# A change to a kernel

A Trainium2 kernel in raw Bass. Each change is traced through the code before it is run; then its result is given, and at the end why.

## The inputs

The reference program's inputs, by name, type and shape:

~~~text
L0_attn_x: float32 [4, 1024, 256]
L0_attn_wq: float32 [256, 256]
L0_attn_bq: float32 [256]
L0_attn_wk: float32 [256, 256]
L0_attn_bk: float32 [256]
L0_attn_wv: float32 [256, 256]
L0_attn_bv: float32 [256]
L0_attn_wo: float32 [256, 256]
L0_attn_bo: float32 [256]
L0_ffn_sg_w: float32 [512, 256]
L0_ffn_su_w: float32 [512, 256]
L0_ffn_sd_w: float32 [256, 512]
L0_ffn_router_w: float32 [8, 256]
L0_ffn_routing_bias: float32 [8]
L0_ffn_wg: float32 [8, 512, 256]
L0_ffn_wu: float32 [8, 512, 256]
L0_ffn_wd: float32 [8, 256, 512]
L1_attn_Wq: float32 [256, 256]
L1_attn_bq: float32 [256]
L1_attn_Wk: float32 [256, 64]
L1_attn_bk: float32 [64]
L1_attn_Wv: float32 [256, 64]
L1_attn_bv: float32 [64]
L1_attn_Wo: float32 [256, 256]
L1_attn_bo: float32 [256]
L1_ffn_gate_w: float32 [8, 256]
L1_ffn_W1: float32 [8, 384, 256]
L1_ffn_W2: float32 [8, 256, 192]
L1_ffn_Ws1: float32 [768, 256]
L1_ffn_Ws2: float32 [256, 384]
~~~

## The kernel

This version passes the check below. Parts that the changes do not touch are left out, as marked.

~~~python
import concourse.bass as bass
from concourse import mybir
from contextlib import ExitStack, contextmanager
F32 = mybir.dt.float32
F32R = mybir.dt.float32r
BF16 = mybir.dt.bfloat16
I32 = mybir.dt.int32
ALU = mybir.AluOpType
ACT = mybir.ActivationFunctionType
AX = mybir.AxisListType
P = 128
B, N, D = 4, 1024, 256
T = B * N // P
TB = N // P
KD = D // P
EPS = 1e-5
HEADS, DH = 16, 16
HPB = P // DH
# ... lines 19 to 22 left out
def ge(eng, sem, value):
    if not (isinstance(value, int) and value <= 0):
        eng.wait_ge(sem, value)
def tiles(eng, n, unroll, step):
    for u in range(unroll):
        step(u, u)
    if n > unroll:
        with eng.Fori(1, n // unroll) as k:
            for u in range(unroll):
                step(k * unroll + u, u)
class Core:
    def __init__(self, nc, ctx):
# ... lines 35 to 37 left out
        self.xt = self.y[:, :, :].bitcast(F16).rearrange("p t (a k q) -> p t a k q", a=2, k=KD)
        self.mean_var = ctx.enter_context(nc.sbuf_tensor("mean_var", [P, T, 2], F32))
        self.rstd = ctx.enter_context(nc.sbuf_tensor("rstd", [P, T], F32))
# ... lines 41 to 43 left out
class Phase:
# ... lines 45 to 50 left out
    def sb(self, name, shape, dt=F32):
        return self.ctx.enter_context(self.nc.sbuf_tensor(f"{self.name}_{name}", shape, dt))
    def ps(self, banks=1):
        first, self.next_bank = self.next_bank, self.next_bank + banks
        return self.psum[:, first * 512:(first + banks) * 512]
# ... lines 56 to 109 left out
def x_statistics(core, x_dram, w_dram, w_high, w_low):
    nc = core.nc
    with Phase(nc, "in") as ph:
        stats = Stats(ph, "x")
        given = ph.sb("w_given", [P, KD, 3 * D])
        x_in = [ph.sem(f"x_in{b}") for b in range(B)]
# ... lines 116 to 118 left out
        with ph.block() as block:
            @block.sync
            def _(sp):
                sp.dma_start(core.x[:, 0:TB, :], x_dram[0, :, :, :]).then_inc(x_in[0], 16)
                for k in range(KD):
                    sp.dma_start(given[:, k, :], w_dram[k * P:(k + 1) * P, :]).then_inc(w_in[k], 16)
                for b in range(1, B):
                    sp.dma_start(core.x[:, b * TB:(b + 1) * TB, :], x_dram[b, :, :, :]).then_inc(x_in[b], 16)
# ... lines 127 to 132 left out
            def _(dve):
                for b in range(B):
                    at = slice(b * TB, (b + 1) * TB)
                    dve.wait_ge(x_in[b], 16)
                    for i in range(b * TB, (b + 1) * TB):
                        nc.vector.bn_stats(stats.halves[:, i, :], core.x[:, i, :]).then_inc(x_stats, 1)
                    dve.wait_ge(x_stats, (b + 1) * TB)
                    stats.aggregate(dve, b * TB, TB, b, core.mean_var[:, at, 0], 0.5)
# ... lines 141 to 146 left out
            def _(pool):
                for b in range(B):
                    at = slice(b * TB, (b + 1) * TB)
                    stats.rstd(pool, core.rstd[:, at], b * TB, TB, b, core.minus_half[:, at], eps_added, rstd_done)
                pool.wait_ge(rstd_done, B)
# ... lines 152 to 171 left out
class BiasRows:
# ... lines 173 to 184 left out
    def sync_load(self, sp):
        sp.dma_start(self.given[:, :], self.row.to_broadcast([2, self.width])).then_inc(self.given_in, 16)
# ... lines 187 to 209 left out
OUT_SCALE = 16.0 * 64.0
def projected_residual(core, name, wo_dram, bias_row, shared, o_dram=None):
# ... lines 212 to 219 left out
    with Phase(nc, name) as ph:
# ... lines 221 to 227 left out
        bias = BiasRows(ph, bias_row, D, 2, OUT_SCALE)
        BANKS = 4 if o_dram is None else 2
        turn_ps = [ph.ps() for j in range(BANKS)]
        out_ps = [ph.ps() for j in range(BANKS)]
        if o_dram is not None:
            open_ps = [ph.ps(2) for j in range(2)]
            o_in = [[ph.sb(f"o_in{j}{kv}", [P, 4 * P]) for kv in range(NKV)] for j in range(2)]
            recip = [ph.sb(f"recip{j}", [P, 2 * HEADS]) for j in range(2)]
# ... lines 236 to 241 left out
        def pair(tile, p):
            return tile[:, 2 * p:2 * p + 2, :]
        def halves_of(ps):
            return ps[:, :].rearrange("p (t d) -> p t d", t=2)
        with ph.block() as block:
            @block.sync
            def _(sp):
                if o_dram is not None:
                    for u in range(2 * B):
# ... lines 251 to 253 left out
                        if u == 0:
                            weights.sync_load(sp)
                            bias.sync_load(sp)
                else:
                    weights.sync_load(sp)
                    bias.sync_load(sp)
            @block.gpsimd
            def _(pool):
                bias.gpsimd_ones()
# ... lines 263 to 276 left out
            def _(pe):
# ... lines 278 to 286 left out
                def turn(p):
                    if o_dram is not None:
                        pe.wait_ge(normalised, p + 1)
                    ge(pe, low, p - BANKS + 1)
                    for t in range(2):
                        for k in range(KD):
                            at = (t * KD + k) * P
                            last = nc.tensor.transpose(turn_ps[p % BANKS][:, at:at + P],
                                                       core.y[:, 2 * p + t, k * P:(k + 1) * P], core.ident[:, :])
                    last.then_inc(turned, 1)
                def project(p):
# ... lines 298 to 300 left out
                    nc.tensor.matmul(out[:, :], bias.ones[:, 0:P], bias.rows[:, :, :].rearrange("r t d -> r (t d)"),
                                     start=True, stop=False)
                    for t in range(2):
                        n = 0
                        for k in range(KD):
                            for at, wt in ((at_high, wo_high), (at_high, wo_low), (at_low, wo_high)):
                                n += 1
                                last = nc.tensor.matmul(out[:, t * D:(t + 1) * D], at[p % 4][:, t, k, :], wt[:, k, :],
# ... lines 309 to 313 left out
                for p in range(LEAD + 1):
                    turn(p)
# ... lines 316 to 318 left out
                bias.tensor_ready(pe)
                for p in range(PAIRS):
                    project(p)
                    if p + LEAD + 1 < PAIRS:
                        turn(p + LEAD + 1)
# ... lines 324 to 326 left out
            def _(act):
# ... lines 328 to 332 left out
                def keep(p):
                    act.wait_ge(projected, p + 1)
                    nc.scalar.activation(pair(core.y, p), halves_of(out_ps[p % BANKS]), ACT.Copy, scale=1.0 / OUT_SCALE)\
                        .then_inc(kept, 1)
                def scale(p):
                    act.wait_ge(shifted, next(n for n, (a, b) in enumerate(GROUPS_OF) if p < b) + 1)
                    for i in (2 * p, 2 * p + 1):
                        nc.scalar.activation(core.y[:, i, :], core.y[:, i, :], ACT.Identity,
                                             bias=shift_y[:, i:i + 1], scale=rstd_y[:, i:i + 1]).then_inc(scaled, 1)
# ... lines 342 to 346 left out
                bias.scalar_round(act)
# ... lines 348 to 359 left out
            def _(dve):
                def normalise(p):
                    dve.wait_ge(opened, p + 1)
                    heads = open_ps[p % 2][:, :].rearrange("p (h c) -> p h c", c=32)
                    nc.vector.reciprocal(recip[p % 2][:, :], heads[:, :, DH]).then_inc(recip_done, 1)
                    dve.wait_ge(recip_done, p + 1)
                    nc.vector.tensor_tensor(pair(core.y, p).rearrange("p t (h d) -> p (t h) d", d=DH),
                                            heads[:, :, 0:DH],
                                            recip[p % 2][:, :].unsqueeze(2).to_broadcast([P, 2 * HEADS, DH]),
# ... lines 369 to 399 left out
                def add(p):
                    dve.wait_ge(scaled, 2 * p + 2)
                    nc.vector.tensor_tensor(pair(core.x, p), pair(core.y, p), pair(core.x, p), ALU.add)\
# ... lines 403 to 419 left out
                bias.vector_rows(dve, core.ident)
# ... lines 421 to 445 left out
def linear_attention(core, qkv_high, qkv_low, bias_q_col, bias_kv_row, zero_drams, coming):
    nc = core.nc
    G = 4
    GROUPS_B = TB // G
    with Phase(nc, "la") as ph:
        xhat = [ph.sb(f"xhat{j}", [P, D]) for j in range(2)]
        xt_high = [ph.sb(f"xt_high{h}", [P, KD, G * P], F32R) for h in range(GROUPS_B)]
        xt_low = [ph.sb(f"xt_low{h}", [P, KD, G * P], F32R) for h in range(GROUPS_B)]
        kv_lin = [ph.sb(f"kv_lin{j}", [P, 2 * KD, P + 1]) for j in range(2)]
        k_exp = [ph.sb(f"k_exp{j}", [P, KD, P]) for j in range(2)]
        k_relu = [ph.sb(f"k_relu{j}", [P, KD, P]) for j in range(2)]
        k_map = [ph.sb(f"k_map{j}", [P, KD, P]) for j in range(2)]
# ... lines 458 to 477 stand in the diff
                                    "z_done", "y_done")}
# ... lines 479 to 496 stand in the diff
                sp.dma_start(bias_q[:, :], bias_q_col).then_inc(s["bias_in"], 16)
                sp.dma_start(bias_kv[:, :], bias_kv_row.to_broadcast([P, 2 * D])).then_inc(s["bias_in"], 16)
                for q in range(CHUNKS):
                    sp.wait_ge(s["numbered"], q + 1)
                    for zero_dram in zero_drams:
                        flat = zero_dram.rearrange("j p d -> (j p) d").rearrange("(p r) d -> p r d", p=P)
                        sp.dma_start(flat[:, q * BLANK_TILES:(q + 1) * BLANK_TILES, :], blank[q % 2][:, :, :])\
                            .then_inc(zeros_out[q % 2], 16)
                coming.sync_load(sp)
            @block.gpsimd
            def _(pool):
                for j in range(2):
                    nc.gpsimd.memset(kv_lin[j][:, :, P:P + 1], 1.0).then_inc(s["ones_set"], 1)
                nc.gpsimd.memset(head_mask[:, :], 1.0).then_inc(s["masks"], 1)
                nc.gpsimd.memset(zcol_mask[:, :], 1.0).then_inc(s["masks"], 1)
                done = 2
                for m, pattern in ((head_mask, [[DH, HPB], [0, DH]]), (zcol_mask, [[DH, HPB]])):
                    view = m[:, :].rearrange("p (h c) -> p h c", c=DH) if m is head_mask else m[:, :]
# ... lines 515 to 519 left out
                    nc.gpsimd.affine_select(out=view, in_=view, compare_op=ALU.is_ge, fill=0.0, base=DH - 1,
# ... lines 521 to 525 left out
                for q in range(CHUNKS):
                    ge(pool, zeros_out[q % 2], q // 2 * 32)
                    nc.gpsimd.iota(blank[q % 2][:, :, D].bitcast(I32), pattern=[[1, BLANK_TILES]],
                                   base=2 * B * N + q * BLANK_TILES, channel_multiplier=SLOT_TILES)\
                        .then_inc(s["numbered"], 1)
            @block.vector
            def _(dve):
# ... lines 533 to 540 left out
                def low(i, w):
                    dve.wait_ge(s["high"], i + 1)
                    h, u = w // G % GROUPS_B, w % G
# ... lines 544 to 554 left out
                                            bias_kv[:, :].rearrange("p (k c) -> p k c", c=P), ALU.add)\
                        .then_inc(s["linear"], 1)
                def map_k(i, j):
                    dve.wait_ge(s["expd"], i + 1)
                    dve.wait_ge(s["relud"], i + 1)
                    ge(dve, s["summed"], i - 1)
                    nc.vector.scalar_tensor_tensor(out=k_map[j][:, :, :], in0=k_exp[j][:, :, :], scalar=1.0,
                                                   in1=k_relu[j][:, :, :], op0=ALU.min, op1=ALU.add)\
                        .then_inc(s["k_done"], 1)
# ... lines 564 to 595 stand in the diff
                        low(i + 2, w + 2)
                    if real(i + 3):
                        norm(i + 3, 1 - j)
                    if real(i):
                        add_bias(i, j)
# ... lines 601 to 616 stand in the diff
                def high(i, w):
# ... lines 618 to 629 stand in the diff
                    nc.scalar.activation(k_exp[j][:, :, :], kv_lin[j][:, 0:KD, 0:P], ACT.Exp).then_inc(s["expd"], 1)
                    nc.scalar.activation(k_relu[j][:, :, :], kv_lin[j][:, 0:KD, 0:P], ACT.Relu)\
                        .then_inc(s["relud"], 1)
# ... lines 633 to 655 stand in the diff
                    pe.wait_ge(s["xhat_done"], i + 1)
                    ge(pe, s["low"], i - 1)
                    for k in range(KD):
                        last = nc.tensor.transpose(turn_ps[j][:, k * P:(k + 1) * P], xhat[j][:, k * P:(k + 1) * P],
                                                   core.ident[:, :])
                    last.then_inc(s["turned"], 1)
                def project_kv(i, w):
                    pe.wait_ge(s["low"], i + 1)
                    ge(pe, s["linear"], i - 1)
                    n = 0
                    h, u = w // G, w % G
                    for k in range(KD):
                        for xt, wt in ((xt_high, qkv_high), (xt_low, qkv_high), (xt_high, qkv_low)):
                            n += 1
                            last = nc.tensor.matmul(kv_proj_ps[w % 2][:, :], xt[h][:, k, u * P:(u + 1) * P],
                                                    wt[:, k, D:3 * D], start=(n == 1), stop=(n == 3 * KD))
# ... lines 672 to 683 stand in the diff
                    pe.wait_ge(s["k_done"], i + 1)
                    if first:
                        ge(pe, s["kv_done"], batches_before * KD)
                    for k in range(KD):
                        last = nc.tensor.matmul(kv_sum[:, k, :], k_map[j][:, k, :], kv_lin[j][:, KD + k, :],
# ... lines 689 to 703 stand in the diff
                    if real(i + 2):
                        turn(i + 2, j)
                    if real(i):
# ... lines 707 to 720 stand in the diff
        self.nc, self.rstd = ph.nc, rstd
        self.halves = ph.sb(f"{name}_halves", [P, T, 6])
        self.spread, self.var, self.shift = (ph.sb(f"{name}_{n}", [P, T]) for n in ("spread", "var", "shift"))
        self.counted, self.summed, self.var_done, self.rstd_done, self.shift_done = (
            ph.sem(f"{name}_{n}") for n in ("counted", "summed", "var_done", "rstd_done", "shift_done"))
    def count(self, i, source):
        self.nc.vector.bn_stats(self.halves[:, i, :], source[:, i, :]).then_inc(self.counted, 1)
    def sums(self, dve, n, first, last):
        nc, at = self.nc, slice(first, last)
# ... lines 730 to 744 left out
        nc, at = self.nc, slice(first, last)
# ... lines 746 to 751 left out
class AttentionInputs:
    def __init__(self, ph, q_dram, k_dram):
        self.q_dram, self.k_dram = q_dram, k_dram
        self.q_stack = [ph.sb(f"q_stack{h}", [P, HEADS, N // 2], F16) for h in range(2)]
# ... lines 756 to 759 left out
    def load_q(self, sp, b, h, kv):
        heads = slice(kv * GROUPS, (kv + 1) * GROUPS)
        for side in self.SIDES:
            for r, part in enumerate((0, 0, 1)):
                sp.dma_start(self.q_stack[h][side + r * DH:side + (r + 1) * DH, heads, :],
                             self.q_dram[part, kv * GROUPS * DH:(kv + 1) * GROUPS * DH,
                                         bass.ds(b * N + h * (N // 2), N // 2)]
                             .rearrange("(h d) t -> d h t", d=DH)).then_inc(self.q_in[h][kv], 16)
    def load_k(self, sp, dst, sems, b, kv):
        for side in self.SIDES:
            for r, part in enumerate((0, 1, 0)):
                sp.dma_start(dst[side + r * DH:side + (r + 1) * DH, kv, :],
                             self.k_dram[part, kv * DH:(kv + 1) * DH, bass.ds(b * N, N)]).then_inc(sems[kv], 16)
    def load_first(self, sp):
        for kv in range(NKV):
            self.load_k(sp, self.k_max, self.kmax_in, 0, kv)
            self.load_q(sp, 0, 0, kv)
class QKV:
    WIDTHS = (P, P, NKV * DH)
# ... lines 779 to 781 left out
def gathered_residual(core, name, y_rows, qkv=None, out_dram=None):
    nc = core.nc
    PAIRS = T // 2
    G = 4
# ... lines 786 to 789 left out
    VD = NKV * DH
    by_choice = y_rows[0:2 * B * N, :].rearrange("(c t p) d -> p c t d", c=2, p=P)
    with Phase(nc, name) as ph:
# ... lines 793 to 797 left out
        if qkv is not None:
# ... lines 799 to 805 left out
            bias = BiasRows(ph, qkv.bias_qk_row, 2 * P + VD, 1, W_SCALE)
            bias_v = ph.sb("bias_v", [P, VD])
            turn_ps = [ph.ps() for j in range(2)]
            q_ps = [[ph.ps() for m in range(2)] for j in range(2)]
            k_ps = ph.ps()
            v_ps = ph.ps()
# ... lines 812 to 816 left out
            def projected_ps(g, m):
                return (q_ps[g % 2][m] if m < 2 else k_ps)[0:QKV.WIDTHS[m], :]
# ... lines 819 to 821 left out
        def pair(tile, p):
# ... lines 823 to 827 left out
        with ph.block() as block:
            @block.sync
            def _(sp):
# ... lines 831 to 844 left out
                def store_out(g):
                    sp.wait_ge(x_ready, 2 * g + 2)
                    first = g * G % TB
                    sp.dma_start(out_dram[g * G // TB, :, first:first + G, :], core.x[:, g * G:(g + 1) * G, :])\
# ... lines 849 to 851 left out
                if qkv is not None:
                    weights.sync_load(sp)
                    bias.sync_load(sp)
                    sp.dma_start(bias_v[:, :], qkv.bias_v_row.to_broadcast([P, VD])).then_inc(v_bias_in, 16)
# ... lines 856 to 873 left out
            def _(pool):
                if qkv is not None:
                    nc.gpsimd.memset(qkv.v_all[:, :, :, DH:32], 0.0).then_inc(v_cleared, 1)
                    bias.gpsimd_ones()
                    pool.wait_ge(v_cleared, 1)
                    nc.gpsimd.memset(qkv.v_all[:, :, :, DH:DH + 1], 1.0).then_inc(v_cleared, 1)
# ... lines 880 to 888 left out
            def _(pe):
                if qkv is None:
                    return
                def turn(p):
                    pe.wait_ge(xhat_done, 2 * p + 2)
                    ge(pe, low, p - 1)
                    for t in range(2):
                        for k in range(KD):
                            at = (t * KD + k) * P
                            last = nc.tensor.transpose(turn_ps[p % 2][:, at:at + P],
                                                       xhat[p % 4][:, t, k * P:(k + 1) * P], core.ident[:, :])
                    last.then_inc(turned, 1)
                def project(g):
                    pe.wait_ge(low, 2 * g + 2)
                    j = g % 2
                    for m, width in enumerate(QKV.WIDTHS):
                        ge(pe, low_kept, 3 * (g - 2) + m + 1 if m < 2 else 3 * (g - 1) + m + 1)
                        cols, out = slice(m * P, m * P + width), projected_ps(g, m)
                        nc.tensor.matmul(out, bias.rows[:, 0, cols], bias.ones[:, :], start=True, stop=False)
                        n = 0
                        for k in range(KD):
                            for wt, xt in ((weights.high, xt_high), (weights.low, xt_high), (weights.high, xt_low)):
                                n += 1
                                last = nc.tensor.matmul(out, wt[:, k, cols], xt[j][:, k, :], start=False,
# ... lines 913 to 915 left out
                    for u in range(G):
                        n = 0
                        for k in range(KD):
                            for xt, wt in ((xt_high, weights.high), (xt_high, weights.low), (xt_low, weights.high)):
                                n += 1
                                last = nc.tensor.matmul(v_ps[:, u * VD:(u + 1) * VD],
                                                        xt[j][:, k, u * P:(u + 1) * P],
                                                        wt[:, k, 2 * P + VD:2 * P + 2 * VD],
# ... lines 924 to 926 left out
                bias.tensor_ready(pe)
                for g in range(NG):
                    for p in pairs_of(g):
                        turn(p)
                    project(g)
            @block.scalar
            def _(act):
                def scale(g):
                    act.wait_ge(y_norm.shift_done, g + 1)
                    for i in tiles_of(g):
                        nc.scalar.activation(core.y[:, i, :], core.y[:, i, :], ACT.Identity,
                                             bias=y_norm.shift[:, i:i + 1], scale=rstd_y[:, i:i + 1])\
                            .then_inc(scaled, 1)
                def normalise(g):
                    act.wait_ge(x_norm.shift_done, g + 1)
                    for p in pairs_of(g):
                        ge(act, turned, p - 3)
                        for t in range(2):
                            i = 2 * p + t
                            nc.scalar.activation(xhat[p % 4][:, t, :], core.x[:, i, :], ACT.Identity,
                                                 bias=x_norm.shift[:, i:i + 1], scale=core.rstd[:, i:i + 1])\
# ... lines 948 to 961 left out
                if qkv is not None:
                    weights.scalar_high(act)
                    bias.scalar_round(act)
# ... lines 965 to 979 left out
            def _(dve):
                def add_first(p):
                    dve.wait_ge(came[p % HELD], p // HELD * 32 + 32)
                    nc.vector.tensor_tensor(pair(core.y, p), got[p % HELD][:, 0, :, :], pair(core.y, p), ALU.add)\
                        .then_inc(first_added, 1)
                def add_second(p):
                    dve.wait_ge(first_added, p + 1)
                    nc.vector.tensor_tensor(pair(core.y, p), got[p % HELD][:, 1, :, :], pair(core.y, p), ALU.add)\
                        .then_inc(added, 1)
                def add(p):
                    dve.wait_ge(scaled, 2 * p + 2)
                    nc.vector.tensor_tensor(pair(core.x, p), pair(core.y, p), pair(core.x, p), ALU.add)\
# ... lines 992 to 1009 left out
                def keep_v(g):
# ... lines 1011 to 1014 left out
                    nc.vector.scalar_tensor_tensor(
                        out=qkv.v_all[:, g * G:(g + 1) * G, :, 0:DH],
                        in0=v_ps[:, 0:G * VD].rearrange("p (t h d) -> p t h d", t=G, d=DH), scalar=1.0 / W_SCALE,
                        in1=bias_v[:, :].rearrange("p (h d) -> p h d", d=DH).unsqueeze(1)
                        .to_broadcast([P, G, NKV, DH]), op0=ALU.mult, op1=ALU.add).then_inc(v_kept, 1)
                for g in range(NG + DRAIN):
                    if g == 1 and qkv is not None:
                        weights.vector_low(dve)
                        bias.vector_rows(dve, core.ident)
# ... lines 1024 to 1050 left out
def softmax_attention(core, inputs, v_all, o_dram, coming):
# ... lines 1052 to 1056 left out
    ROWS = 3 * DH
    SIDES = (0, 64)
    UNITS = 2 * B
# ... lines 1060 to 1071 left out
    with Phase(nc, "sa") as ph:
# ... lines 1073 to 1079 left out
        st_ps = [ph.ps() for j in range(3)]
        mx_ps = [ph.ps(2) for j in range(2)]
        o_ps = ph.ps()
# ... lines 1083 to 1093 left out
        with ph.block() as block:
            @block.gpsimd
            def _(pool):
# ... lines 1097 to 1115 left out
                for n in range(BLOCKS + 2):
# ... lines 1117 to 1119 left out
                    if n >= 2:
                        store_o(n - 2)
                        b, h, kv = place(n - 2)
                        if h == 1 and b + 1 < B:
# ... lines 1124 to 1127 left out
            def _(sp):
# ... lines 1129 to 1137 left out
                def after_scores(n):
                    b, h, kv = place(n)
                    if b + 1 < B:
# ... lines 1141 to 1144 left out
                def after_maxima(n):
                    b, h, kv = place(n)
                    if h == 1 and b + 1 < B:
# ... lines 1148 to 1162 left out
            def _(pe):
# ... lines 1164 to 1207 left out
                def score(step, g):
                    n, kt = step // KT, step % KT
                    b, h, kv = place(n)
                    at = GROUPS * step + g
                    rows = slice(SIDES[g % 2], SIDES[g % 2] + ROWS + 1)
                    if g == 0 and kt == 0:
                        pe.wait_ge(max_in[n % 2], MAX_IN * (n // 2 + 1))
                        if h == 0:
                            pe.wait_ge(kmain_in[kv], (b + 1) * 96)
                    ge(pe, s["expd"], bank_free(at))
                    nc.tensor.matmul(st_ps[bank_of(at)][:, :], k_main[rows, kv, kt * P:(kt + 1) * P],
                                     q_stack[h][rows, kv * GROUPS + g, :], start=True, stop=True)\
                        .then_inc(s["scored"], 1)
# ... lines 1221 to 1225 left out
                for step in range(BLOCKS * KT):
# ... lines 1227 to 1232 left out
                    for g in range(GROUPS):
# ... lines 1234 to 1239 left out
                        score(step, g)
# ... lines 1241 to 1246 left out
            def _(act):
# ... lines 1248 to 1256 left out
                def exponential(step, g):
# ... lines 1258 to 1263 left out
                    nc.scalar.activation(probs[at % 16][:, :], st_ps[bank_of(at)][:, :], ACT.Exp,
# ... lines 1265 to 1281 left out
E = 8
# ... lines 1283 to 1285 left out
W_SCALE = 64.0
H_SCALE = 16.0
class Weights:
# ... lines 1289 to 1296 left out
        at = half * self.UP + k * 2 * self.F
        return self.all[:, e, at + first:at + last]
    def down(self, half, e, k):
        at = 2 * self.UP + half * self.DOWN + k * D
# ... lines 1301 to 1303 left out
    def part_source(self, up_dram, down_dram, e, u):
        if u < 2:
            return up_dram[e, u * P:(u + 1) * P, :].unsqueeze(1)
# ... lines 1307 to 1310 left out
        at = half * self.UP + u * 2 * self.F if u < 2 else 2 * self.UP + half * self.DOWN + (u - 2) * cols
# ... lines 1312 to 1322 left out
class SharedGiven:
    def __init__(self, ph, F, up_dram, down_dram, router_dram):
        KF = -(-F // P)
        rows, self.rows = F // KF, (P, P, F // KF, P)
        self.sources = (up_dram[0, 0:P, :].unsqueeze(1), up_dram[0, P:2 * P, :].unsqueeze(1),
# ... lines 1328 to 1330 left out
        self.at = [slice(sum(sizes[:n]), sum(sizes[:n + 1])) for n in range(4)]
# ... lines 1332 to 1361 left out
def shared_expert(core, name, w, x_rows, r, w_next, next_dram, filled):
# ... lines 1363 to 1369 left out
    with Phase(nc, name) as ph:
# ... lines 1371 to 1374 left out
        lin_ps = [ph.ps() for j in range(2)]
        gate_ps = [ph.ps() for j in range(2)]
        y_ps = [ph.ps() for j in range(2)]
        s = {k: ph.sem(k) for k in ("x_ready", "x_again", "tail_set", "gated", "lined", "silu_done",
                                    "hidden_done", "h_high", "h_low", "downed", "y_done")}
# ... lines 1380 to 1386 left out
        def real(i):
            return not isinstance(i, int) or 0 <= i < n
        def slots(eng, slot):
            def turn(k):
                for u in range(UNROLL):
                    slot(k, u)
            for k in range(TURNS):
                turn(k)
            slot(TURNS, 0)
            slot(TURNS, 1)
        with ph.block() as block:
# ... lines 1398 to 1406 left out
            def _(pool):
# ... lines 1408 to 1410 left out
                for i in range(n):
# ... lines 1412 to 1415 left out
                    for c in range(2):
                        if c == 1:
                            pool.wait_ge(s["x_again"], i + 1)
                        pool.indirect_dma_start(flat_rows,
                                                bass.IndirectOffsetOnAxis(ap=r.slots[:, i, c:c + 1], axis=0),
# ... lines 1421 to 1425 left out
            def _(act):
# ... lines 1427 to 1444 left out
                def slot(k, u):
                    i, j = k * UNROLL + u, u % 2
                    if real(i):
                        silu(i, j)
                        cut_high(k, u)
                    if real(i + 2):
                        again(i + 2)
                    if real(i):
                        hidden_high(i, j)
                again(0)
                again(1)
                slots(act, slot)
            @block.vector
            def _(dve):
# ... lines 1459 to 1477 left out
                def finish(i, j):
                    dve.wait_ge(s["downed"], i + 1)
                    nc.vector.tensor_scalar(core.y[:, i, :], y_ps[j][:, 0:D], 1.0 / (H_SCALE * W_SCALE), None, ALU.mult)\
                        .then_inc(s["y_done"], 1)
# ... lines 1482 to 1486 left out
                def slot(k, u):
                    i, j = k * UNROLL + u, u % 2
                    if real(i - 2):
                        finish(i - 2, j)
                    if real(i + 3):
                        norm(i + 3)
                    if real(i):
                        cut_low(k, u)
                    if real(i):
                        multiply(i, j)
                    if real(i):
                        hidden_low(i, j)
                for i in range(3):
                    norm(i)
                slots(dve, slot)
                dve.wait_ge(s["y_done"], n)
            @block.tensor
            def _(pe):
# ... lines 1505 to 1511 left out
                def up(out, i, column):
                    for f in range(KF):
                        at = column + f * P
                        last = three(out[:, f * P:(f + 1) * P], lambda a, k: w.up(a, 0, k, at, at + P),
                                     lambda b, k: core.xt[:, i, b, k, :], KD)
                    return last
                def down(i, j):
                    pe.wait_ge(s["h_low"], i + 1)
                    ge(pe, s["y_done"], i - 1)
                    three(y_ps[j][:, 0:D], lambda a, k: ht[j][a][:, k * P:(k + 1) * P],
                          lambda b, k: w.down(b, 0, k), KF).then_inc(s["downed"], 1)
                def slot(k, u):
                    i, j = k * UNROLL + u, u % 2
                    if real(i):
                        ge(pe, s["silu_done"], i - 1)
                        up(gate_ps[j], i, F).then_inc(s["gated"], 1)
                        ge(pe, s["hidden_done"], i - 1)
                        up(lin_ps[j], i, 0).then_inc(s["lined"], 1)
                    if real(i - 1):
                        down(i - 1, 1 - j)
                slots(pe, slot)
def routed_experts(core, name, w, x_rows, y_rows, expert_of, space):
# ... lines 1534 to 1539 left out
    with Phase(nc, name) as ph:
# ... lines 1541 to 1544 left out
        xt = [[ph.sb(f"xt_{x}{j}", [P, KD, P], F16) for x in ("high", "low")] for j in range(2)]
# ... lines 1546 to 1549 left out
        xt_ps = [ph.ps() for j in range(2)]
        lin_ps = [ph.ps() for j in range(2)]
# ... lines 1552 to 1560 left out
        with ph.block() as block:
# ... lines 1562 to 1569 left out
            def _(pool):
                nc.clear_and_free_semaphores(ended)
                for i in range(n):
                    pool.wait_ge(s["y_done"], i + 1)
# ... lines 1574 to 1605 left out
            def _(dve):
# ... lines 1607 to 1623 left out
                def finish(i, j):
# ... lines 1625 to 1627 left out
                    nc.vector.tensor_scalar(y_sb[j][:, :], y_ps[j][:, 0:D], x_in[i % ROWS_HELD][:, D + 1:D + 2],
                                            1.0 / (H_SCALE * W_SCALE), ALU.mult, ALU.mult)\
                        .then_inc(s["y_done"], 1)
# ... lines 1631 to 1643 left out
                dve.wait_ge(s["y_done"], n)
            @block.tensor
            def _(pe):
# ... lines 1647 to 1654 left out
                def turn(i, j):
                    pe.wait_ge(x_loaded[i % ROWS_HELD], i // ROWS_HELD * 16 + 16)
                    ge(pe, s["xt_low"], i - 1)
                    for k in range(KD):
                        last = nc.tensor.transpose(xt_ps[j][:, k * P:(k + 1) * P], x_in[i % ROWS_HELD][:, k * P:(k + 1) * P],
                                                   core.ident[:, :])
                    last.then_inc(s["x_turned"], 1)
# ... lines 1662 to 1713 left out
        self.slots = ph.sb("slots", [P, T, 2], I32)
# ... lines 1715 to 1718 left out
def route(core, name, r, normalise, top, index):
    nc = core.nc
    with Phase(nc, name) as ph:
# ... lines 1722 to 1726 left out
        before = ph.sb("before", [P, P])
# ... lines 1728 to 1734 left out
        slot = ph.sb("slot", [P, T, E])
# ... lines 1736 to 1748 left out
        with ph.block() as block:
            @block.gpsimd
            def _(pool):
# ... lines 1752 to 1757 left out
                nc.gpsimd.iota(r.row_of, pattern=[[P, T], [B * N, 2]], base=0, channel_multiplier=1).then_inc(masks, 1)
# ... lines 1759 to 1762 left out
            def _(pe):
                pe.wait_ge(masks, 6)
                pe.wait_ge(both_done, 1)
                flat = both[:, :, :].rearrange("p t e -> p (t e)")
                nc.tensor.matmul(rank_ps[:, 0:T * E], before[:, :], flat, start=True, stop=True)
                nc.tensor.matmul(total_ps[:, 0:T * E], ones[:, :], flat, start=True, stop=True).then_inc(counted, 1)
            @block.scalar
            def _(act):
                act.wait_ge(exp_ready, 1)
                nc.scalar.activation(expd[:, :, :], shifted[:, :, :], ACT.Exp).then_inc(exp_done, 1)
# ... lines 1773 to 1840 left out
def router_logits(core, name, router, bias_row, top, index):
    nc = core.nc
    G = 2
    NG = T // G
    ROUND = 4
    xt = core.xt
    with Phase(nc, name) as ph:
        bias = ph.sb("bias", [P, E])
# ... lines 1849 to 1857 left out
        with ph.block() as block:
            @block.sync
            def _(sp):
                if bias_row is not None:
                    sp.dma_start(bias[:, :], bias_row.to_broadcast([P, E])).then_inc(s["bias_in"], 16)
            @block.tensor
            def _(pe):
                def turn(g):
                    pe.wait_ge(s["xhat_done"], g * G + G)
                    ge(pe, s["low"], g - 1)
                    for u in range(G):
                        for k in range(KD):
                            at = u * KD + k
                            last = nc.tensor.transpose(turn_ps[g % 2][:, at * P:(at + 1) * P],
                                                       xhat[g % 2][:, u, k * P:(k + 1) * P], core.ident[:, :])
                    last.then_inc(s["turned"], 1)
# ... lines 1874 to 1962 left out
        core = Core(nc, ctx)
# ... lines 1964 to 2036 left out
~~~

## The check

Each version is built for the chip and then run in the instruction-level simulator with its race detector on. The run must end, and the outputs must be finite and agree with the reference within bounds. A version can fail by a data race, a semaphore race, a deadlock, NaN or inf, wrong values, a read of memory that it has not written, or a refusal by the build. The simulator fills memory that was never written with NaN and refuses most reads of bytes that still belong to an earlier tile.

## Change 1, to the kernel above

~~~diff
--- before.py
+++ after.py
@@ -458,20 +458,21 @@
         q_exp = [ph.sb(f"q_exp{m}", [P, G * P]) for m in range(KD)]
         q_relu = [ph.sb(f"q_relu{m}", [P, G * P]) for m in range(KD)]
         qT = [ph.sb(f"qT{h}", [P, KD, G * P]) for h in range(GROUPS_B)]
-        kv = ph.sb("kv", [P, KD, P + HPB])
+        kv = [ph.sb(f"kv{j}", [P, KD, P + HPB]) for j in range(2)]
         head_mask = ph.sb("head_mask", [P, P])
         zcol_mask = ph.sb("zcol_mask", [P, HPB])
-        z = [ph.sb(f"z{j}", [P, HEADS]) for j in range(2)]
+        z = [ph.sb(f"z{j}", [P, 2, KD, HPB]) for j in range(2)]
         bias_q = ph.sb("bias_q", [P, KD])
         bias_kv = ph.sb("bias_kv", [P, 2 * D])
         blank = [ph.sb(f"blank{j}", [P, BLANK_TILES, ROW]) for j in range(2)]
         turn_ps = [ph.ps() for j in range(2)]
         kv_proj_ps = [ph.ps() for j in range(2)]
-        q_ps = [ph.ps() for m in range(KD)]
+        q_ps = ph.ps()
         kv_ps = ph.ps()
-        num_ps = ph.ps()
+        num_ps = ph.ps(2)
         kv_sum = kv_ps[:, 0:KD * (P + 1)].rearrange("p (k c) -> p k c", k=KD)
-        num = num_ps[:, 0:KD * (P + HPB)].rearrange("p (k c) -> p k c", k=KD)
+        num = num_ps[:, :].rearrange("p (t c) -> p t c", t=2)[:, :, 0:KD * (P + HPB)]\
+            .rearrange("p t (k c) -> p t k c", k=KD)
         s = {n: ph.sem(n) for n in ("bias_in", "ones_set", "zeroed", "masks", "xhat_done", "turned",
                                     "high", "low", "projected", "linear", "expd", "relud", "k_done", "summed",
                                     "numbered", "kv_done", "q_projected", "q_expd", "q_relud", "q_done", "numer", "z_eps",
@@ -479,18 +480,15 @@
         zeros_out = [ph.sem(f"zeros_out{j}") for j in range(2)]
         CHUNKS = SLOT_TILES // BLANK_TILES
         def real(i):
-            return not isinstance(i, int) or 0 <= i < T
+            return 0 <= i < T
         def queries_before(b, w):
             return b * GROUPS_B + w // G - 1, (w // G - 1) % GROUPS_B
-        def slots(eng, slot):
-            def turn(b):
-                for w in range(TB):
-                    slot(b, w)
-            turn(0)
-            with eng.Fori(1, B - 1) as b:
-                turn(b)
-            turn(B - 1)
-            turn(B)
+        def slots(slot):
+            for at in range(T + TB + 2):
+                slot(*divmod(at, TB))
+        def pair_at(b, w):
+            pair = (b * TB + w - TB - 2) // 2
+            return pair if w % 2 == 0 and 0 <= pair < T // 2 else None
         with ph.block() as block:
             @block.sync
             def _(sp):
@@ -564,32 +562,36 @@
                 def map_q(g, h, m):
                     dve.wait_ge(s["q_expd"], g * KD + (m + 1))
                     dve.wait_ge(s["q_relud"], g * KD + (m + 1))
-                    ge(dve, s["numer"], g * G - G)
+                    ge(dve, s["numer"], (g - 1) * (G // 2))
                     nc.vector.scalar_tensor_tensor(out=qT[h][:, m, :], in0=q_exp[m][:, :], scalar=1.0,
                                                    in1=q_relu[m][:, :], op0=ALU.min, op1=ALU.add)\
                         .then_inc(s["q_done"], 1)
                 def keep_kv(b):
                     dve.wait_ge(s["summed"], b * TB + TB)
-                    ge(dve, s["numer"], b * TB)
+                    ge(dve, s["numer"], (b - 1) * (TB // 2))
                     for k in range(KD):
-                        nc.vector.tensor_tensor(kv[:, k, 0:P], kv_sum[:, k, 0:P], head_mask[:, :], ALU.mult)
-                        nc.vector.tensor_scalar(kv[:, k, P:P + HPB], zcol_mask[:, :], kv_sum[:, k, P:P + 1], None,
+                        nc.vector.tensor_tensor(kv[b % 2][:, k, 0:P], kv_sum[:, k, 0:P], head_mask[:, :], ALU.mult)
+                        nc.vector.tensor_scalar(kv[b % 2][:, k, P:P + HPB], zcol_mask[:, :], kv_sum[:, k, P:P + 1], None,
                                                 ALU.mult).then_inc(s["kv_done"], 1)
-                def scores(i, j):
-                    dve.wait_ge(s["numer"], i + 1)
-                    zj = z[j][:, :].rearrange("p (k h) -> p k h", k=KD)
-                    nc.vector.tensor_scalar(zj, num[:, :, P:P + HPB], 1e-6, None, ALU.add).then_inc(s["z_eps"], 1)
-                    dve.wait_ge(s["z_eps"], i + 1)
-                    nc.vector.reciprocal(z[j][:, :], z[j][:, :]).then_inc(s["z_done"], 1)
-                    dve.wait_ge(s["z_done"], i + 1)
+                def denominators(n):
+                    dve.wait_ge(s["numer"], n + 1)
+                    zn = z[n % 2][:, :, :, :]
+                    nc.vector.tensor_scalar(zn, num[:, :, :, P:P + HPB], 1e-6, None, ALU.add).then_inc(s["z_eps"], 1)
+                    dve.wait_ge(s["z_eps"], n + 1)
+                    flat = zn.rearrange("p t k h -> p (t k h)")
+                    nc.vector.reciprocal(flat, flat).then_inc(s["z_done"], 1)
+                def scores(n):
+                    dve.wait_ge(s["z_done"], n + 1)
                     for k in range(KD):
                         last = nc.vector.tensor_tensor(
-                            core.y[:, i, k * P:(k + 1) * P].rearrange("p (h c) -> p h c", c=DH),
-                            num[:, k, 0:P].rearrange("p (h c) -> p h c", c=DH),
-                            z[j][:, k * HPB:(k + 1) * HPB].unsqueeze(2).to_broadcast([P, HPB, DH]), ALU.mult)
+                            core.y[:, 2 * n:2 * n + 2, k * P:(k + 1) * P].rearrange("p t (h c) -> p t h c", c=DH),
+                            num[:, :, k, 0:P].rearrange("p t (h c) -> p t h c", c=DH),
+                            z[n % 2][:, :, k, :].unsqueeze(3).to_broadcast([P, 2, HPB, DH]), ALU.mult)
                     last.then_inc(s["y_done"], 1)
                 def slot(b, w):
                     i, j = b * TB + w, w % 2
+                    if w == 1 and 1 <= b <= B:
+                        keep_kv(b - 1)
                     if real(i - 1):
                         map_k(i - 1, 1 - j)
                     if real(i + 2):
@@ -601,16 +603,16 @@
                     g, h = queries_before(b, w)
                     if w % G >= 2 and real(g * G):
                         map_q(g, h, w % G - 2)
-                    if w == 0 and real(i - 1):
-                        keep_kv(b - 1)
-                    if real(i - TB):
-                        scores(i - TB, j)
+                    if pair_at(b, w) is not None:
+                        denominators(pair_at(b, w))
+                    if w % 2 == 1 and pair_at(b, w - 1) is not None:
+                        scores(pair_at(b, w - 1))
                 norm(0, 0)
                 norm(1, 1)
                 low(0, 0)
                 norm(2, 0)
                 low(1, 1)
-                slots(dve, slot)
+                slots(slot)
             @block.scalar
             def _(act):
                 act.wait_ge(s["bias_in"], 32)
@@ -618,12 +620,10 @@
                     act.wait_ge(s["turned"], i + 1)
                     h, u = w // G % GROUPS_B, w % G
                     if u == 0:
-                        group = i // G if isinstance(i, int) else queries_of["group"]
-                        ge(act, s["q_projected"], group * KD - KD)
+                        ge(act, s["q_projected"], (i // G - 1) * KD)
                     nc.scalar.activation(xt_high[h][:, :, u * P:(u + 1) * P],
                                          turn_ps[w % 2][:, 0:D].rearrange("p (k t) -> p k t", k=KD), ACT.Copy)\
                         .then_inc(s["high"], 1)
-                queries_of = {}
                 def parts_k(i, j):
                     act.wait_ge(s["linear"], i + 1)
                     ge(act, s["k_done"], i - 1)
@@ -633,23 +633,24 @@
                 def parts_q(g, m):
                     act.wait_ge(s["q_projected"], g * KD + (m + 1))
                     ge(act, s["q_done"], g * KD + (m - 1))
-                    nc.scalar.activation(q_exp[m][:, :], q_ps[m][:, :], ACT.Exp, bias=bias_q[:, m:m + 1])\
+                    nc.scalar.activation(q_exp[m][:, :], q_ps[:, :], ACT.Exp, bias=bias_q[:, m:m + 1])\
                         .then_inc(s["q_expd"], 1)
-                    nc.scalar.activation(q_relu[m][:, :], q_ps[m][:, :], ACT.Relu, bias=bias_q[:, m:m + 1])\
+                    nc.scalar.activation(q_relu[m][:, :], q_ps[:, :], ACT.Relu, bias=bias_q[:, m:m + 1])\
                         .then_inc(s["q_relud"], 1)
                 def slot(b, w):
                     i, j = b * TB + w, w % 2
-                    queries_of["group"] = b * GROUPS_B + (w + 2) // G
+                    g, h = queries_before(b, w)
+                    if w % G == 1 and real(g * G):
+                        parts_q(g, 0)
                     if real(i + 2):
                         high(i + 2, w + 2)
                     if real(i):
                         parts_k(i, j)
-                    g, h = queries_before(b, w)
-                    if w % G in (1, 2) and real(g * G):
-                        parts_q(g, w % G - 1)
+                    if w % G == 2 and real(g * G):
+                        parts_q(g, 1)
                 high(0, 0)
                 high(1, 1)
-                slots(act, slot)
+                slots(slot)
             @block.tensor
             def _(pe):
                 def turn(i, j):
@@ -672,12 +673,12 @@
                     last.then_inc(s["projected"], 1)
                 def project_q(g, h, m):
                     pe.wait_ge(s["low"], g * G + G)
-                    ge(pe, s["q_relud"], g * KD + (m - 1))
+                    ge(pe, s["q_relud"], g * KD + m)
                     n = 0
                     for k in range(KD):
                         for wt, xt in ((qkv_high, xt_high), (qkv_high, xt_low), (qkv_low, xt_high)):
                             n += 1
-                            last = nc.tensor.matmul(q_ps[m][:, :], wt[:, k, m * P:(m + 1) * P], xt[h][:, k, :],
+                            last = nc.tensor.matmul(q_ps[:, :], wt[:, k, m * P:(m + 1) * P], xt[h][:, k, :],
                                                     start=(n == 1), stop=(n == 3 * KD))
                     last.then_inc(s["q_projected"], 1)
                 def sum_kv(i, j, first, last_of_batch, batches_before):
@@ -689,15 +690,17 @@
                                                 start=(first and k == 0),
                                                 stop=(last_of_batch and k == KD - 1))
                     last.then_inc(s["summed"], 1)
-                def score(b, w):
-                    i = b * TB + w
-                    pe.wait_ge(s["kv_done"], b * KD + KD)
-                    pe.wait_ge(s["q_done"], b * (GROUPS_B * KD) + (w // G + 1) * KD)
-                    ge(pe, s["y_done"], i)
-                    h, u = w // G, w % G
-                    for k in range(KD):
-                        last = nc.tensor.matmul(num[:, k, :], qT[h][:, k, u * P:(u + 1) * P], kv[:, k, :],
-                                                start=True, stop=True)
+                def score(n):
+                    b, w = 2 * n // TB, 2 * n % TB
+                    h = w // G
+                    pe.wait_ge(s["kv_done"], (b + 1) * KD)
+                    pe.wait_ge(s["q_done"], (b * GROUPS_B + h + 1) * KD)
+                    ge(pe, s["y_done"], n)
+                    for t in range(2):
+                        u = w % G + t
+                        for k in range(KD):
+                            last = nc.tensor.matmul(num[:, t, k, :], qT[h][:, k, u * P:(u + 1) * P],
+                                                    kv[b % 2][:, k, :], start=True, stop=True)
                     last.then_inc(s["numer"], 1)
                 def slot(b, w):
                     i, j = b * TB + w, w % 2
@@ -707,14 +710,14 @@
                         project_kv(i, w)
                     if real(i - 1):
                         sum_kv(i - 1, 1 - j, w == 1, w == 0, b)
-                    if real(i - TB):
-                        score(b - 1, w)
+                    if pair_at(b, w) is not None:
+                        score(pair_at(b, w))
                     g, h = queries_before(b, w)
                     if w % G < KD and real(g * G):
                         project_q(g, h, w % G)
                 turn(0, 0)
                 turn(1, 1)
-                slots(pe, slot)
+                slots(slot)
     return [(zeros_out[j], (CHUNKS + 1 - j) // 2 * 32) for j in range(2)]
 class Norm:
     def __init__(self, ph, name, rstd):
~~~

### Trace

1. The hunks, in order.
- Buffers: `kv` becomes two tiles `[P, 2, 136]`; `z` becomes two tiles `[P, 2, 2, 8]`. `q_ps` goes from two banks to one and `num_ps` from one to two; `num` gains a pair dimension t.
- Control: `real` is static, `slots` unrolls `range(T + TB + 2)`, and `pair_at` is new.
- DVE: `map_q` and `keep_kv` guards count pairs in `numer`. `scores` splits into `denominators` and `scores`. `keep_kv` moves to the head of slot w=1.
- ACT: the `high` guard is static, `parts_q` reads the single `q_ps`, and `parts_q(g, 0)` moves to the slot's head.
- PE: the `project_q` guard changes and `score` does two tiles.

2. Constants: T=32, TB=8, G=4, GROUPS_B=2, KD=2, HPB=8. `range(42)` gives at=0..41, with divmod up to (5, 1). `pair_at` is (at-10)//2 for even at: at=8 gives -1 and None, at=10 gives 0, at=26 gives 8, at=40 gives 15. `scores` runs at odd at: 11 gives pair 0, 41 gives pair 15. All 16 pairs get both calls. `keep_kv(b - 1)` runs at 9, 17, 25, 33. Are the trailing slots harmless? At 40, i=40 is not real and g=9 gives 36, not real, so only pair 15's work remains.

3. PSUM space: 2 + 2 + 1 + 1 + 2 = 8 banks, against 2+2+2+1+1 = 8 before. Each t of `num` starts at 512 floats, a bank of its own, and uses 272 of it. Each `score` matmul writes 136 columns of one bank. Both k matmuls in a bank have `start=True`; the Trainium skill's PSUM page says the flag clears bits and not data, and neither group accumulates, so k=0's values survive k=1's start. SBUF grows by 1088 + 128 bytes per partition; `BLANK_TILES` and `ROW` are left out, so no total can be formed, and the growth is small.

4. Is the single `q_ps` bank protected? `ge(pe, s["q_relud"], g * KD + m)`: project (0,0) needs 0, (0,1) needs 1, (3,0) needs 6, (7,1) needs 15. Each is exactly the number of earlier projections, so the Relu of the preceding one has finished. The Exp of the same bank precedes that Relu in ACT's strict FIFO. `parts_q` waits `q_projected` ≥ g*2+m+1, so the read follows its own write and the next write waits on that read. Bank conflict is excluded the same way.

5. Does that tighter handshake hang? Group g is handled in slots 4g+4 to 4g+7. PE ends slot 4 with project_q(0,0). ACT opens slot 5 with `parts_q(0, 0)`, waiting `q_projected` 1. PE ends slot 5 with project_q(0,1), waiting `q_relud` 1, which ACT gives before slot 5's `high`. ACT does `parts_q(0, 1)` at the end of slot 6. DVE runs `map_q` m=0 at the end of slot 6 and m=1 at the end of slot 7. Every wait points backward, or to an earlier position in the same slot. Had `parts_q(g, 0)` stayed after `parts_k`, ACT would first need that slot's `add_bias`; the move removes that dependency.

6. A middle trip, at=12 and 13.
- PE slot 12: turn(14) needs `xhat_done` 15, from norm(14) in DVE slot 11. project_kv(12) needs `low` 13, from DVE slot 10. sum_kv(11) needs `k_done` 12, from map_k(11) early in DVE slot 12, which needs ACT's `parts_k(11)` in slot 11. score(1) needs `y_done` 1, from DVE slot 11. project_q(2,0) needs `low` 12 (slot 9) and `q_relud` 4 (ACT slot 10).
- DVE slot 12: low(14) needs `high` 15, ACT slot 12, which needs PE's turn(14) at the head of slot 12. `denominators(1)` waits `numer` 2, from PE slot 12's score, which needs nothing later from DVE.
- ACT slot 13 opens on `q_projected` 5, from PE slot 12. DVE slot 13 ends with `scores(1)`.
No cycle closes.

7. The batch edge. PE slot 8 does sum_kv(7) with last_of_batch, giving `summed` 8. DVE slot 9 opens with `keep_kv(0)` waiting `summed` 8. PE slot 9 sum_kv(8) has first true and waits `kv_done` 1*2 = 2 before its start clears `kv_sum`. It also needs `k_done` 9, from map_k(8) after `keep_kv(0)` in the same DVE slot. Order holds, with no circular wait. Last edge: at=33 `keep_kv(3)` waits 32 sums; sum_kv(31) is PE slot 32.

8. Could `kv[b % 2]` be overwritten early? `keep_kv(2)` needs `numer` ≥ 4, which is pairs 0..3, all of batch 0. `keep_kv(3)` needs 8, all of batch 1. The guard is exact. score(n) waits `(b + 1) * KD`: pair 4 (b=1) needs 4, given at slot 17, while its score is at 18. Both column ranges 0:128 and 128:136 of both k are written, so no unwritten element is read.

9. `qT[h]`. Group g replaces group g-2, whose pairs end at 2(g-2)+1, so numer must be 2g-2 = `(g - 1) * (G // 2)`. For g=2 it is 2: pair 1 is scored at slot 12, map_q(2,0) at 14. For g=7 it is 12: pair 11 is at slot 32, map_q at 34. score(n) waits `q_done` ≥ (2b+h+1)*2: n=0 needs 2 (slots 6 and 7), n=15 has b=3, w=6, h=1 and needs 16 (slot 35). Its u is w%4+t, 2 and 3. Indices agree.

10. `xt_high` reuse: the guard `(i // G - 1) * KD` for i=8 is 2, meaning group 0's two projections. high(8) runs in slot 6, project_q(0,1) in slot 5. For i=28 it is 12, group 5, projected in slots 24 and 25 against high in slot 26. `project_kv` of that group came earlier on PE. The reserved part of `low` is left out, but its shown wait on `high` follows ACT's guard.

11. `q_exp[m]` reuse: `q_done` ≥ g*2+m-1 equals map_q(g-1,m) completed. Exact.

12. `num` and `z`. score(n) waits `y_done` ≥ n, so `scores(n-1)` and the earlier `denominators(n-1)` have read both banks. `denominators(n)` waits `numer` n+1, which lies behind that `y_done` n, so z[n%2]'s last reader, `scores(n-2)`, is finished. Reciprocal waits `z_eps` n+1; `scores` waits `z_done` n+1. The same-engine read-after-write hazard that the Trainium skill's VectorE page warns of is thus covered by semaphores.

13. Operands. `zn` is contiguous [2,2,8]; `num[:, :, :, P:P + HPB]` has three free dims with steps 512, 136, 1. `scores` has t/h/c patterns of three free dims, z's last step 0. The scalar-operands page names three 3-D patterns for tensor_tensor, and SBUF's page keeps partitions in a separate channel count, so three fit. Only one tensor input is PSUM; the advanced-details page allows reading several banks in one instruction. z's head index k*8+h matches column k*128+h*16 of y. Values agree.

14. End: `scores(15)` writes y tiles 30 and 31 at slot 41, with no later wait in the block. The removed loop likewise ended on scores; the block's exit lines are left out, so that closure is not shown here. The mask wait for `keep_kv` is also in lines left out, 533 to 540 being the place before any use.

15. Weighing: every guard came out exact and the slot order has no cycle. The riskiest new access is the single `q_ps` overwritten by project_q(g,1), closed by `ge(pe, s["q_relud"], g * KD + m)`. Remaining doubt is SBUF space and unseen lines. The forecast is a pass.

Verdict before the run: it passes the check (chance of passing: 88 in 100).

### Result

The version passed the check. It also gave the right result on a Trainium2 chip.

## Why change 1 passed

A near version deadlocked:

~~~text
DeadlockException: Deadlock detected!
simulate(): machine quiescent with 5 timeline(s) still parked — deadlock:
  Core 0: DVE is stuck at I-877 (EventSemaphore, just before kernel.py:573): la_summed (Sem131) is 32 and must be >= 40. Everything found on this core that adds to it has run; PE I-1813 (Matmult, kernel.py:689) is the last in program order.
  Core 0: PL is stuck at I-1882 (EventSemaphore, just before kernel.py:188): barrier_Pool_Activation_PE_DVE_SP_gather (Sem96) is 3 and must be >= 4. DVE I-1878 (EventSemaphore, just before kernel.py:373) would add 1, but comes 9 instructions after I-877, where DVE is stuck; 52 more instructions would add to it.
[cut]
~~~

From that version to this one:

~~~diff
--- before.py
+++ after.py
@@ -591,5 +591,5 @@
                 def slot(b, w):
                     i, j = b * TB + w, w % 2
-                    if w == 1 and b >= 1:
+                    if w == 1 and 1 <= b <= B:
                         keep_kv(b - 1)
                     if real(i - 1):
~~~

The place that could most easily break is the tail of the unrolled loop. `for at in range(T + TB + 2)` runs at = 0..41 and `divmod(41, TB)` is (5, 1). So w == 1 is met at at = 1, 9, 17, 25, 33 and 41, with b = 0 to 5, while only batches 0 to 3 exist. The line `if w == 1 and 1 <= b <= B:` admits b = 1 to 4, hence `keep_kv(0)` to `keep_kv(3)`, whose last wait is `summed` ≥ 3·8+8 = 32. PE makes exactly 32 increments, the last from `sum_kv(31)` in slot 32.

The near version has `b >= 1` instead. At (5, 1) it calls `keep_kv(4)`, which waits for 4·8+8 = 40. The message names just this: DVE I-877, `la_summed` "is 32 and must be >= 40", with every instruction that adds to it already run. Pool's barrier at 3 of 4 is the consequence, since DVE's arrival I-1878 comes after I-877.

The deciding rule comes from the code and the message: a wait value must not exceed the total of its increments. The other guards that change 1 rewrites, among them `ge(pe, s["q_relud"], g * KD + m)` on the single `q_ps`, also count exactly. The chip run was correct too.

The trace in hindsight. The forecast was right. Step 2 decided it: it carried `divmod` to (5, 1) and listed `keep_kv` at 9, 17, 25 and 33, which is correct. It did not name the bound `b <= B` that excludes 41; its check of trailing slots spoke of 40 only, and step 15 named `q_ps` as the riskiest access. Steps 4 to 12 recount correctly, such as `q_relud` 15 for (7, 1) and `numer` 12 for g = 7. Step 10 rested partly on left-out lines of `low`; step 14 left the block's exit and the place of the mask wait to unseen lines, the latter a guess. The result settles the open doubt on SBUF space, and the check met no fault at the exit or the masks.

To carry over. When a loop with a peeled tail is unrolled into one padded range, list every trip at which each guarded call fires, the last partial row included, and compare its wait value with the total number of increments.
